# A change to a kernel

A Trainium2 kernel in raw Bass. Each change is traced through the code before it is run; then its result is given, and at the end why.

## The inputs

The reference program's inputs, by name, type and shape:

~~~text
x: float32 [6250, 256]
src: int32 [100000]
dst: int32 [100000]
L0_gnn_W_self: float32 [256, 256]
L0_gnn_W_neigh: float32 [256, 256]
L0_gnn_b: float32 [256]
L0_ffn_gamma: float32 [256]
L0_ffn_beta: float32 [256]
L0_ffn_Wr: float32 [256, 8]
L0_ffn_br: float32 [8]
L0_ffn_W1: float32 [8, 256, 512]
L0_ffn_b1: float32 [8, 512]
L0_ffn_W2: float32 [8, 512, 256]
L0_ffn_b2: float32 [8, 256]
~~~

## The kernel

This version passes the check below. Parts that the changes do not touch are left out, as marked.

~~~python
import math
from contextlib import ExitStack
import concourse.bass as bass
from concourse import mybir
P = 128
F32 = mybir.dt.float32
I32 = mybir.dt.int32
U32 = mybir.dt.uint32
ALU = mybir.AluOpType
ACT = mybir.ActivationFunctionType
AX = mybir.AxisListType
EPS = 1e-5
# ... lines 13 to 29 left out
DENSE_BLOCKS = (0, 3, 6, 9, 18, 47)
# ... lines 31 to 43 left out
BLOCK_STEPS = {"turn": (0, 0), "copy": (1, 0), "product": (2, 1), "x1": (3, 1), "root": (3, 1), "normal": (4, 2),
# ... lines 45 to 49 left out
DENSE_STEPS = {"hidden": (0, 0), "bias": (1, 0), "gelu": (1, 0), "result": (2, 1), "sum": (3, 1)}
def plan(NB, NG, NE):
# ... lines 52 to 57 left out
    block_at = {step: [] for step in BLOCK_STEPS}
    for n in range(NB):
        if n == NB - 1:
            first = NG + 1
        else:
            first = max(done_at[n] + 3, AHEAD + math.ceil(FINISH_GAP[0] * min(n, FIRST_LIST + LIST_STEP) + FINISH_GAP[1] * max(n - FIRST_LIST - LIST_STEP, 0)), block_at["turn"][-1] + 3 if n else 0)
        if n >= late:
            first = max(first, *(block_at[step][-1] - at[1] for step, at in BLOCK_STEPS.items()))
            if n == late:
                first = max(first, block_at["choose"][-1] + 1 - BLOCK_STEPS["product"][1])
        for step, at in BLOCK_STEPS.items():
            block_at[step].append(first + at[n >= late])
    placed = [n + 1 - sum(d <= n for d in DENSE_BLOCKS) for n in range(NB)]
# ... lines 71 to 76 left out
    for d, n in enumerate(DENSE_BLOCKS):
        for e in range(NE):
            at = max(at + DENSE_GAP[FIRST_LIST + LIST_STEP <= n < late], block_at["copy_normal"][n] + 1)
            runs.append((at, False, NE * d + e))
    at = 0.0
    for c, (n, upto) in enumerate(lists):
        ready = max(block_at["scatter"][n], block_at["list"][n]) + 2
# ... lines 84 to 93 left out
    dense_at = {step: [] for step in DENSE_STEPS}
    tile_at = {step: [] for step in TILE_STEPS}
    slot = 0
    for at, is_tile, i in sorted(runs):
# ... lines 98 to 102 left out
        else:
            for step, off in DENSE_STEPS.items():
                dense_at[step].append(slot + off[DENSE_BLOCKS[i // NE] >= late])
    tile_at["add"] = [max(tile_at["add"][:j + 1]) for j in range(len(tight))]
# ... lines 107 to 109 left out
    for tiles, upto in (*claimed, (lists[-1][1] - UNCLAIMED, LAST_CLAIM), (lists[-1][1], NB - 3)):
        at = max(at, tile_at["add"][tiles - 1] + 4)
        for m in range(len(merges) and merges[-1][0] + 1, upto + 1):
            if m not in DENSE_BLOCKS:
                merges.append((m, tiles, at if tiles <= lists[-2][1] and at < NG else None))
                at += 2
    return done_at, block_at, dense_at, lists, tile_at, list_of, order, merges
def build(nc, x, src, dst, w_self, w_neigh, b_gnn, gamma, beta, w_r, b_r, w1, b1, w2, b2, out):
    NP, D = x.shape
    NB = NP // P
    NT = src.shape[1]
    NG = NT // GT
    DK = D // P
    NE, _, H = w1.shape
    HK = H // P
    R = D + 1
# ... lines 126 to 128 left out
    first_of = [sum(CHUNKS[:c]) for c in range(len(CHUNKS) + 1)]
# ... lines 130 to 132 left out
    done_at, block_at, dense_at, lists, tile_at, list_of, order, merges = plan(NB, NG, NE)
    NJ = len(list_of)
    EARLY = NE * len(DENSE_BLOCKS)
    UNITS = EARLY + NJ
# ... lines 137 to 140 left out
    unit_of_dense = [order.index((False, u)) for u in range(EARLY)]
    rank = [n - sum(d < n for d in DENSE_BLOCKS) for n in range(NB)]
    for d, n in enumerate(DENSE_BLOCKS):
        assert n + 2 >= NB or dense_at["sum"][NE * d] < block_at["choose"][n + 2]
        assert d < 1 or dense_at["hidden"][NE * d - 1] <= block_at["copy_normal"][n]
    for step, of_tile in (("hidden", "hidden"), ("bias", "bias"), ("gelu", "gelu"), ("result", "result"), ("sum", "weigh")):
        slots_of = [tile_at[of_tile][i] if is_tile else dense_at[step][i] for is_tile, i in order]
        assert all(slots_of[i] < slots_of[i + 1] or order[i][0] and order[i + 1][0] and slots_of[i] == slots_of[i + 1]
                   for i in range(UNITS - 1))
    DENSE = max(block_at["router"][NB - 1], tile_at["hidden"][-1] + 1)
    END = max(tile_at["add"][-1] + 1, DENSE + NE + 1)
# ... lines 152 to 157 left out
    with ExitStack() as ctx:
# ... lines 159 to 173 left out
        agg = sb("agg", [P, NB + 1, D + 1])
# ... lines 175 to 288 left out
        hot_ready, summed, copied, moved, added = (sem(n) for n in ("hot_ready", "summed", "copied", "moved", "added"))
# ... lines 290 to 292 left out
        class Pass:
            def __init__(self, name, planned):
# ... lines 295 to 306 left out
                self.normal = one("normal")
# ... lines 308 to 349 left out
        main, again = Pass("p", True), Pass("r", False)
# ... lines 351 to 355 left out
        LAST = NB - 1
# ... lines 357 to 363 left out
        def blocks_in(t, step, ahead=0):
            return [n for n in range(NB) if block_at[step][n] - ahead == t]
        def routed_in(t, step):
            return [n for n in blocks_in(t, step) if n < LAST and n not in DENSE_BLOCKS]
        def tiles_in(t, step, ahead=0):
            return [j for j in range(NJ) if tile_at[step][j] - ahead == t]
        def early_in(t, step, ahead=0):
            return [u for u in range(EARLY) if dense_at[step][u] - ahead == t]
        def merges_in(t, ahead=0):
            return [i for i in range(STAGE_MERGES) if merges[i][2] - ahead == t]
        def merges_beside(e):
            return range(STAGE_MERGES + sum(MERGES_BESIDE[:e]), min(STAGE_MERGES + sum(MERGES_BESIDE[:e + 1]), len(merges)))
# ... lines 376 to 387 left out
        def sums_by(t):
            return sum(added_in(u) <= t for u in range(NG))
# ... lines 390 to 393 left out
        def _(sp):
            def hold(s, v):
                if isinstance(v, int) and v == 0:
                    return
                sp.wait_ge(s, v)
                if not isinstance(v, int):
                    sp.sem_inc(gate_sp, 1)
# ... lines 401 to 446 left out
            def store_dense(d):
                sp.wait_ge(d_sum, 2 * NE * (d + 1))
                sp.dma_start(nodes(out, NB - 1 - DENSE_BLOCKS[d]), x1_of(main, DENSE_BLOCKS[d])).then_inc(d_out, 16)
# ... lines 450 to 471 left out
            for t in range(END):
# ... lines 473 to 496 left out
                for u in early_in(t, "sum", -1):
                    if u % NE == NE - 1 and DENSE_BLOCKS[u // NE] < LAST - 1:
# ... lines 499 to 512 left out
            if DENSE_BLOCKS[-1] == LAST - 1:
                sp.wait_ge(added, NG)
                store_dense(len(DENSE_BLOCKS) - 1)
            for i in range(STAGE_MERGES, len(merges)):
                store_merged(i)
            sp.wait_ge(d_sum, 2 * (EARLY + NE))
# ... lines 519 to 521 left out
            sp.wait_ge(d_out, 16 * (len(DENSE_BLOCKS) + 1 + len([k for k in merge_buffer if k >= STAGE_BUFFERS])))
# ... lines 523 to 551 left out
            def hold(s, v):
                if isinstance(v, int) and v == 0:
                    return
                pool.wait_ge(s, v)
                if not isinstance(v, int):
                    pool.sem_inc(gate_pool, 1)
# ... lines 558 to 658 left out
        def _(act):
            def hold(s, v):
                if isinstance(v, int) and v == 0:
                    return
                act.wait_ge(s, v)
                if not isinstance(v, int):
                    act.sem_inc(gate_act, 1)
# ... lines 666 to 718 left out
            def second_row(S, n):
                s = S.slot(S.nth(n), XP)
                hold(S.normal, n + 1)
                act.copy(rows[s][:, 1, 0:D], rows[s][:, 0, 0:D]).then_inc(S.second, 1)
            def copy_normal(S, n):
# ... lines 724 to 728 left out
                if S.planned and n in DENSE_BLOCKS:
                    to = dense_t
                    d = DENSE_BLOCKS.index(n)
# ... lines 732 to 813 left out
        def _(pe):
            def hold(s, v):
                if isinstance(v, int) and v == 0:
                    return
                pe.wait_ge(s, v)
                if not isinstance(v, int):
                    pe.sem_inc(gate_pe, 1)
# ... lines 821 to 846 left out
            def move(t):
                pe.wait_ge(copied, t + 1)
                if t >= 1:
                    pe.wait_ge(added, t)
                pe.matmul(moved_b[:, 0:D + 1], node_hot[t % NODE_HOTS], partial[t % 2], start=True, stop=True).then_inc(moved, 1)
            issued = {"sums": 0, "normal": 0, "product": 0, "router": 0, "count": 0}
            def turn_sums(S, n, b):
                s = S.slot(n, XF)
                hold(S.normal_copied, issued["normal"] if S.planned else n)
# ... lines 856 to 858 left out
                if S.planned:
                    assert sums_by(block_at["turn"][n] - 1) > done_at[n]
                    pe.wait_ge(added, sums_by(block_at["turn"][n] - 1))
# ... lines 862 to 879 left out
            def turn_normal(S, n):
                hold(S.normal, n + 1)
                hold(S.sums_copied, issued["sums"] if S.planned else n + 1)
                issued["normal"] += 1
                turn(sums_b, rows[S.slot(S.nth(n), XP)][:, 0, :]).then_inc(S.normal_turned, 1)
            def router(S, n):
# ... lines 886 to 888 left out
                t = dense_t if S.planned and n in DENSE_BLOCKS else normal_t[S.slot(n, 2)]
# ... lines 890 to 949 left out
            def dense_hidden(e):
# ... lines 951 to 957 left out
                for c in range(HK):
                    for k in range(DK):
                        last = pe.matmul(dense_hidden_b[e % 2][:, c * P:(c + 1) * P], w1_of[w][:, k, c * P:(c + 1) * P],
                                         normal_t[LAST % 2][:, k, :], start=(k == 0), stop=(k == DK - 1))
                last.then_inc(d_hidden, 1)
            def dense_result(e):
# ... lines 964 to 966 left out
                if e >= 2:
                    pe.wait_ge(d_sum, 2 * (EARLY + e - 1))
# ... lines 969 to 972 left out
            for t in range(END):
# ... lines 974 to 979 left out
                for u in early_in(t, "hidden"):
                    if u % NE == 0:
                        pe.wait_ge(main.normal_copied, DENSE_BLOCKS[u // NE] + 1)
# ... lines 983 to 1047 left out
        def _(dve):
            def hold(s, v):
                if isinstance(v, int) and v == 0:
                    return
                dve.wait_ge(s, v)
                if not isinstance(v, int):
                    dve.sem_inc(gate_dve, 1)
# ... lines 1055 to 1165 left out
            def add_sums(t, blk):
                g = NG - 1 - t
                dve.wait_ge(moved, t + 1)
                if t:
                    dve.wait_ge(added, t)
# ... lines 1171 to 1174 left out
                last.then_inc(added, 1)
            def degrees(S, n, b):
                s = S.slot(n, 2)
                after = linker(S.c_degree, 3 * n, 3)
                if S.planned:
                    dve.wait_ge(added, sums_by(block_at["turn"][n]))
# ... lines 1181 to 1200 left out
            def normal(S, n):
# ... lines 1202 to 1209 left out
                if S.planned and n - 1 in DENSE_BLOCKS:
                    hold(S.normal_turned, n)
                dve.tensor_scalar(rows[p][:, 0, 0:D], x1, nmv[s2][:, 0:1], nscale[s2][:, 0:1],
                                  ALU.subtract, ALU.mult).then_inc(S.normal, 1)
# ... lines 1214 to 1281 left out
                after(dve.tensor_tensor(reach[:, 0:k, :], reach[:, 0:k, :], tile_d[:, :].unsqueeze(1).broadcast_to([1, k, NE]), ALU.mult))
                after(dve.tensor_reduce(list_f[:, 1, 0:k], reach[:, 0:k, :], AX.X, ALU.add))
                after(dve.scalar_tensor_tensor(out=list_f[:, 1, 0:k], in0=rows_128[:, 0:k], scalar=tile_0[:, 0:1], in1=list_f[:, 1, 0:k],
                                               op0=ALU.add, op1=ALU.add))
                dve.tensor_scalar(list_i[:, first:upto_n, 1], list_f[:, 1, 0:k], float(NE * CAP + (EMPTY - 1) * P), None, ALU.min).then_inc(S.listed, 1)
            def merge_claim(k):
                link(dve.scalar_tensor_tensor(out=fresh[:, :], in0=handed[:, :], scalar=float(P), in1=snap[:, k, :],
                                              op0=ALU.mult, op1=ALU.is_lt))
                link(dve.tensor_reduce(late[:, k:k + 1], fresh[:, :], AX.X, ALU.add))
            def share_claim():
                k = len(MERGE_CLAIMS)
                link(dve.tensor_scalar(fresh[:, :], small_b[0:1, D + 32:D + 32 + NE], float(SHARE - P), None, ALU.is_gt))
                link(dve.tensor_reduce(late[:, k:k + 1], fresh[:, :], AX.X, ALU.add))
                link(dve.tensor_scalar(full_i[:, :], snap[:, k, :], float(P - 1), None, ALU.add))
                link(dve.tensor_scalar(full_i[:, :], full_i[:, :], 7, None, ALU.arith_shift_right))
                link(dve.tensor_tensor(fresh[:, :], full_i[:, :], ahead_of_list[:, :], ALU.subtract))
                link(dve.tensor_scalar(fresh[:, :], fresh[:, :], float(lists[-1][1] - UNCLAIMED - lists[-2][1]), None, ALU.is_gt))
                link(dve.tensor_reduce(late[:, k + 1:k + 2], fresh[:, :], AX.X, ALU.add))
                link(dve.tensor_reduce(late[:, k + 2:k + 3], late[:, 0:k + 2], AX.X, ALU.add))
                dve.tensor_tensor(missed_i[:, :], late[:, k + 2:k + 3], n_missed[0:1, 1:2], ALU.add).then_inc(miss_ready, 1)
            def add_rows(i):
                k = merge_buffer[i]
                m = merge_b[k]
                after = linker(halved, i, 1)
                dve.wait_ge(taken[i % MERGE_SEMS], 32 * (i // MERGE_SEMS + 1))
                after(dve.tensor_tensor(m[:, 0:D], m[:, 0:D], m[:, D:2 * D], ALU.add))
                dve.tensor_tensor(m[:, 0:D], m[:, 0:D], x1_of(main, merges[i][0]), ALU.add).then_inc(merged, 1)
            def expert(j):
                return load_values(mybir.EngineType.DVE, list_i[0:1, bass.ds(j, 1), 0], NE - 1, **unchecked)[0]
            def hidden_bias(S, u, e):
                hold(S.result, S.freed(u, 2))
                hold(S.hidden, u + 1)
                dve.tensor_tensor(hid[S.slot(u, 2)], hidden_b[:, :].rearrange("p (k t) -> p k t", k=HK),
                                  b1_sb[:, bass.ds(e, 1), :].rearrange("p o k -> p (o k)").unsqueeze(2).broadcast_to([P, HK, P]),
                                  ALU.add).then_inc(S.biased, 1)
            def weighted(S, j, e):
                y = y_out[S.slot(j, XY)]
                after = linker(S.c_y, j, 1)
                tiles_put(hold, S, S.freed(j, XY))
                hold(S.result, S.unit(j) + 1)
                after(dve.tensor_tensor(y[:, :], result_b[:, 0:D], b2_sb[:, bass.ds(e, 1), :].rearrange("p o d -> p (o d)"),
                                        ALU.add))
                dve.tensor_scalar(y[:, :], y[:, :], row[S.slot(j, XR)][:, D:D + 1], None, ALU.mult).then_inc(S.y_set, 1)
            dense_hidden_b, dense_result_b = (hidden_b, bank[0]), (result_b, bank[1])
            def dense_shares(n, first):
                s = n % 2
                dve.wait_ge(main.chosen, n + 1)
                dve.wait_ge(main.shared, n + 1)
                after = linker(d_share, first, 3)
                after(dve.scalar_tensor_tensor(out=two_shares[:, :], in0=signs[:, :], scalar=share[s][:, 0:1], in1=half[:, :],
                                               op0=ALU.mult, op1=ALU.add))
                after(dve.tensor_scalar(spread[0][:, :], choice[s][:, 0, :], two_shares[:, 0:1], None, ALU.mult))
                after(dve.scalar_tensor_tensor(out=spread[1][:, :], in0=choice[s][:, 1, :], scalar=two_shares[:, 1:2],
                                               in1=spread[0][:, :], op0=ALU.mult, op1=ALU.add))
            def early_sum(u):
                y, e = x1_of(main, DENSE_BLOCKS[u // NE]), u % NE
                if u:
                    dve.wait_ge(d_sum, 2 * u)
                dve.scalar_tensor_tensor(out=y, in0=b2_sb[:, e, :], scalar=spread[1][:, e:e + 1], in1=y,
                                         op0=ALU.mult, op1=ALU.add).then_inc(d_sum, 1)
                dve.wait_ge(d_sum, 2 * u + 1)
                dve.wait_ge(main.result, unit_of_dense[u] + 1)
                dve.scalar_tensor_tensor(out=y, in0=result_b[:, 0:D], scalar=spread[1][:, e:e + 1], in1=y,
                                         op0=ALU.mult, op1=ALU.add).then_inc(d_sum, 1)
            def dense_bias(e):
                if e == 0:
                    dve.wait_ge(main.result, UNITS)
                if e >= 2:
                    dve.wait_ge(d_result, e - 1)
                dve.wait_ge(d_hidden, e + 1)
                dve.tensor_tensor(hid[e % 2], dense_hidden_b[e % 2][:, :].rearrange("p (k t) -> p k t", k=HK),
                                  b1_sb[:, e, :].unsqueeze(2).broadcast_to([P, HK, P]), ALU.add).then_inc(d_biased, 1)
            def dense_sum(e):
                y = x1_of(main, LAST)
                dve.wait_ge(d_sum, 2 * (EARLY + e))
                dve.scalar_tensor_tensor(out=y, in0=b2_sb[:, e, :], scalar=spread[1][:, e:e + 1], in1=y,
                                         op0=ALU.mult, op1=ALU.add).then_inc(d_sum, 1)
                dve.wait_ge(d_sum, 2 * (EARLY + e) + 1)
                dve.wait_ge(d_result, e + 1)
                dve.scalar_tensor_tensor(out=y, in0=dense_result_b[e % 2][:, 0:D], scalar=spread[1][:, e:e + 1], in1=y,
# ... lines 1362 to 1368 stand in the diff
            of_tile, window_of = {}, {}
            for t in range(END):
                if t == NG:
                    group_sums(NG)
                if t >= 2 and (t - 2) % GS == 0 and t - 2 < NG:
                    g = NG - 1 - (t - 2)
                    windows = load_values(mybir.EngineType.DVE, block_i[0:1, g - GS + 1:g + 1], NB - 1, **unchecked)
                    for i in range(GS):
                        window_of[t - 2 + i] = windows[GS - 1 - i]
                if t < NG:
                    if t + 2 < RAW:
                        raw_moments(t + 2)
                    if t + 2 < NG:
                        one_hots(t + 2)
                    if t + 2 < RAW:
                        raw_scales(t + 2)
                if t == 3:
                    claims()
                if t == 5:
                    dve.wait_ge(ramp_products, 2)
                    link(dve.tensor_copy(n_missed[0:1, 1:2], small_b[0:1, 2 * D - 1:2 * D]))
                for n in blocks_in(t, "normal"):
                    normal(main, n)
                for u in early_in(t, "bias"):
                    if u == 0:
                        dve.wait_ge(w2_in, 16 * (HK + 2))
                    hidden_bias(main, unit_of_dense[u], u % NE)
                for j in tiles_in(t, "bias"):
                    if j == 0:
                        dve.wait_ge(w2_in, 16 * (HK + 2))
# ... lines 1399 to 1404 stand in the diff
                        hand_out(main, c, lists[c - 1][1] if c else 0, lists[c][1], c == len(lists) - 1)
                        if n in [n for n, m in MERGE_CLAIMS]:
                            merge_claim([n for n, m in MERGE_CLAIMS].index(n))
                if t == block_at["list"][NB - 3] + 4:
                    share_claim()
                for n in routed_in(t, "slots"):
                    slots(main, n, NB - 1 - n)
                for n in blocks_in(t, "choose"):
                    choose(main, n)
                for e in dense_in(t):
                    dense_bias(e)
                    if e == 0:
                        dense_shares(LAST, 3 * len(DENSE_BLOCKS))
                for e in dense_in(t - 1):
                    dense_sum(e)
                    for i in merges_beside(e):
                        add_rows(i)
                for n in blocks_in(t, "x1"):
                    x1_sums(main, n)
                for u in early_in(t, "sum"):
# ... lines 1425 to 1436 stand in the diff
                    degrees(main, n, NB - 1 - n)
                for i in merges_in(t):
                    add_rows(i)
            for i in range(STAGE_MERGES + sum(MERGES_BESIDE), len(merges)):
                add_rows(i)
            n_miss = dve.value_load(missed_i[0:1, 0:1], min_val=0, max_val=2 * NT * P)
            with dve.If(n_miss > 0):
                dve.wait_ge(dst_in, 32)
                dve.tensor_copy(target[:, :], dst_i[:, :])
                for b in range(NB):
                    last = dve.memset(agg[:, b, :], 0.0)
                last.then_inc(m_add, 1)
                dve.wait_ge(m_add, 2)
                with dve.Fori(0, NT) as t:
                    with dve.Fori(0, NB) as w:
                        dve.wait_ge(m_sum, NB * t + w + 1)
                        dve.tensor_scalar(onehot[:, 0, 0, :], iota[:, :], target[:, bass.ds(t, 1)], None,
                                          ALU.is_equal).then_inc(m_hot, 1)
                        dve.wait_ge(m_hot, NB * t + w + 1)
                        m = target[:, bass.ds(t, 1)]
                        dve.tensor_scalar(m, m, float(-P), None, ALU.add)
                        dve.wait_ge(m_sum, NB * t + w + 2)
                        a = agg[:, bass.ds(w, 1), :].rearrange("p o d -> p (o d)")
                        dve.tensor_tensor(a, a, bank[0][:, 0:D + 1], ALU.add).then_inc(m_add, 1)
                        dve.wait_ge(m_add, NB * t + w + 3)
                dve.memset(placed_so_far[:, :], 0.0)
                dve.tensor_scalar(caps[:, :], caps[:, :], float(CAP // SHARE), None, ALU.mult)
                dve.memset(handed[:, :], 0.0).then_inc(edges_done, 1)
                dve.wait_ge(edges_done, 1)
                def finish_again(n):
                    degrees(again, n, n)
                    x1_sums(again, n)
                    normal(again, n)
                    choose(again, n)
                    slots(again, n, n)
                def tile_again(j):
                    e = expert(j)
                    hidden_bias(again, j, e)
                    weighted(again, j, e)
                finish_again(0)
                with dve.Fori(1, NB) as n:
                    finish_again(n)
                hand_out(again, 0, 0, NJ_ALL, True)
                dve.wait_ge(again.listed, 1)
                tile_again(0)
                with dve.Fori(1, NJ_ALL) as j:
                    tile_again(j)
                def merge_again(n):
                    hold(m_gathered, n * 32 + (16 * NT + 32))
                    dve.tensor_tensor(again_b[:, 0:D], again_b[:, 0:D], again_b[:, D:2 * D], ALU.add).then_inc(halved, 1)
                    hold(halved, n + (len(merges) + 1))
                    dve.tensor_tensor(again_b[:, 0:D], again_b[:, 0:D], x1_of(again, n), ALU.add).then_inc(merged, 1)
                merge_again(0)
                with dve.Fori(1, NB) as n:
                    merge_again(n)
def kernel(x, src, dst, L0_gnn_W_self, L0_gnn_W_neigh, L0_gnn_b, L0_ffn_gamma, L0_ffn_beta, L0_ffn_Wr, L0_ffn_br,
           L0_ffn_W1, L0_ffn_b1, L0_ffn_W2, L0_ffn_b2):
    import numpy as np
    import concourse.bacc as bacc
    from concourse.bass_utils import run_bass_kernel_spmd
    n, d = x.shape
    lc = LC * P
    n_pad = -(-n // lc) * lc
    e_pad = -(-len(src) // (P * GT * GS)) * (P * GT * GS)
    def columns(a, fill):
        whole = np.full(e_pad, fill, a.dtype)
        whole[:len(a)] = a
        return np.ascontiguousarray(whole.reshape(-1, P).T)
    x_pad = np.zeros((n_pad, d), x.dtype)
    x_pad[:n] = x
    arrays = {
        "x": x_pad, "src": columns(np.asarray(src), 0), "dst": columns(np.asarray(dst), n_pad - 1),
        "w_self": L0_gnn_W_self, "w_neigh": L0_gnn_W_neigh, "b_gnn": np.reshape(L0_gnn_b, (1, -1)),
        "gamma": np.reshape(L0_ffn_gamma, (-1, P)).T, "beta": np.reshape(L0_ffn_beta, (-1, P)).T,
        "w_r": L0_ffn_Wr, "b_r": np.reshape(L0_ffn_br, (1, -1)),
        "w1": L0_ffn_W1, "b1": np.reshape(L0_ffn_b1, (len(L0_ffn_b1), -1, P)).transpose(2, 0, 1), "w2": L0_ffn_W2, "b2": np.reshape(L0_ffn_b2, (1, -1)),
    }
    nc = bacc.Bacc("TRN2", target_bir_lowering=False, num_devices=1)
    feeds, args = {}, {}
    for name, a in arrays.items():
# ... lines 1517 to 1523 left out
~~~

## The check

Each version is built for the chip and then run in the instruction-level simulator with its race detector on. The run must end, and the outputs must be finite and agree with the reference within bounds. A version can fail by a data race, a semaphore race, a deadlock, NaN or inf, wrong values, a read of memory that it has not written, or a refusal by the build. The simulator fills memory that was never written with NaN and refuses most reads of bytes that still belong to an earlier tile.

## Change 1, to the kernel above

~~~diff
--- before.py
+++ after.py
@@ -1362,7 +1362,7 @@
                                          op0=ALU.mult, op1=ALU.add).then_inc(d_sum, 1)
             def group_sums(t):
                 hold(main.sums_turned, len([n for n in range(LAST) if block_at["turn"][n] <= t]))
-                beside = [u for u in range(EARLY) if DENSE_BLOCKS[u // NE] == LAST - 1 and dense_at["sum"][u] <= t]
+                beside = [u for u in range(EARLY) if DENSE_BLOCKS[u // NE] == LAST - 1 and dense_at["sum"][u] < t + (t > NG)]
                 if beside:
                     dve.wait_ge(d_sum, 2 * (beside[-1] + 1))
                 add_sums(t - 2, window_of.pop(t - 2))
@@ -1399,6 +1399,8 @@
                     dve.wait_ge(main.listed, list_of[j] + 1)
                     of_tile[j] = expert(j)
                     hidden_bias(main, main.unit(j), of_tile[j])
+                if 2 <= t < NG:
+                    group_sums(t)
                 for n in blocks_in(t, "list"):
                     if n in list_at:
                         c = list_at[n]
@@ -1425,12 +1427,10 @@
                     if u % NE == 0:
                         dense_shares(DENSE_BLOCKS[u // NE], 3 * (u // NE))
                     if DENSE_BLOCKS[u // NE] == LAST - 1:
-                        dve.wait_ge(added, sums_by(t - 1))
+                        dve.wait_ge(added, sums_by(t) if t < NG else NG - 1 if t == NG else NG)
                     early_sum(u)
                 for j in tiles_in(t, "weigh"):
                     weighted(main, j, of_tile.pop(j))
-                if 2 <= t < NG:
-                    group_sums(t)
                 if t == NG:
                     group_sums(NG + 1)
                 for n in blocks_in(t, "turn"):
~~~

### Trace

1. The hunks in order.
   - `group_sums`: the filter on `beside` goes from `dense_at["sum"][u] <= t` to `< t + (t > NG)`, which changes the value of the `d_sum` wait.
   - `group_sums(t)` for `2 <= t < NG` is inserted after the tile bias work and ahead of list, slots, choose, x1 and early sum. It touches `sums_turned`, `d_sum`, `moved`, `added`, `moved_b` and `agg`.
   - In the early sums of block `LAST - 1`, the `added` wait goes from `sums_by(t - 1)` to `sums_by(t)`, `NG - 1` or `NG`.
   - The old call after `weighted` is removed. `group_sums(NG + 1)` stays.

2. Number of group calls. Slots 2 to NG-1 give `add_sums(0..NG-3)`, the head of slot NG gives NG-2, and the call with NG+1 gives NG-1. That is NG increments of `added`, each index once and in order. After slot t<NG the count is t-1. `dve.wait_ge(added, t)` inside `add_sums` still names the previous increment.

3. Is `window_of.pop(t - 2)` filled in time? Its load stands at the head of slot t, when `(t - 2) % GS == 0`. At t=2 it fills keys 0..GS-1 before the moved call pops 0. At a middle slot the key comes from the same or an earlier load. No key is popped early.

4. Can the `d_sum` wait name an early sum that is not yet issued? For t<NG the call now precedes `early_sum` of slot t, and `< t` leaves exactly those units out. At t=NG the call is at the slot head, and `< NG` again names only issued sums. At argument NG+1 the filter is `< NG + 2`, the same set as the old `<= NG + 1`. That call sits in slot NG after its early sums, so a unit at NG+1 would block it, but the old code had the same wait in the same place and ran. The old head call at NG also waited for sums `<= NG`, so no such unit of this block sits at NG either. The sets hold.

5. Can the new `added` wait block its own queue? `degrees` waits for `sums_by(block_at["turn"][n])` in its own slot, after that slot's group sum, which fits `sums_by(t)` = t-1 (`added_in` is left out). For t<NG the moved call has already issued that increment. At NG the head call has issued NG-1 of them, and later slots have NG. Every value is reachable. The raised threshold also matches the new predecessor: `early_sum` in slot t now follows `add_sums(t-2)`, and the old threshold t-2 would have left that pair without a wait. The Trainium skill's VectorE page says a same-engine read after write is not safe by DRAIN, so the raise is needed and present.

6. Does the opposite direction still hold? An early sum in slot t is followed by `group_sums(t+1)`, whose filter `< t+1` includes it. The wait of `2 * (beside[-1] + 1)` covers its second increment. Order is kept.

7. Could the earlier place make a cycle? `group_sums(t)` needs `sums_turned` for turns up to t and `moved >= t-1`. The printed `turn_sums` waits for `normal_copied` and `added >= sums_by(turn - 1)`, which is t-2 and was issued in slot t-1. `move(t-2)` waits for `copied` and `added >= t-2`. The `normal` of slot t and both bias steps still precede the call, as do the one-hots. A cycle would need the PE or ACT queue, or one that they wait for, before these turns or moves, to wait for a list, slots, choose, x1, sum or weigh of the same slot. Order inside those queues' slots is left out, so no such wait is shown.

8. `x1_sums` now follows the group sum of its slot. For late blocks turn is +0 and x1 is +1, so `degrees` covers adds only through the turn slot. Does x1 write `agg` bytes that the new preceding add touches? The bodies of `x1_sums` and `x1_of` are left out, so a missing wait there is possible but not shown. `turn_sums` asserts `sums_by(turn - 1) > done_at[n]`, so the block's planned additions end before its turn.

9. `degrees` and `add_rows` in a slot came after the group sum before and still do. Operands and shapes are unchanged.

10. Weighing: the counts, both `d_sum` directions and the `added` thresholds agree with the new order. The riskiest new access is `early_sum` on block `LAST - 1` right behind `add_sums`, closed by `dve.wait_ge(added, sums_by(t) ...)`. What remains is a same-slot cycle or an x1 overlap in unprinted lines. The forecast is a pass.

Verdict before the run: it passes the check (chance of passing: 66 in 100).

### Result

The version failed with a data race.

~~~text
RaceCondition: Single-core race (core 0)
WRITE(agg) without proper synchronization with prior op READ(agg) which is DVE instruction #2559, but this WRITE is only synchronized with DVE instructions through #2558.
Prior Instruction I-27182 : DVE TensorScalarPtr wait:S[p_scattered5]>=192 out=[dt.float32@rows5_set:[[514, 128], [1, 256]]] in=[dt.float32@agg_set+514:[[12850, 128], [1, 256]], dt.float32@nmv0_set:[[2, 128], [1, 1]], dt.float32@nscale0_set:[[1, 128], [1, 1]]] op0=AluOpType.subtract reverse0=False op1=AluOpType.mult reverse1=False apply_transpose=False is_tensor_scalar_addr=False is_scalar_tensor_tensor=False is_tensor_tensor_scan=False negate_second_output=False  update:S[p_normal]++1
Current Instruction I-27214 : DVE TensorScalarPtr out=[dt.float32@agg_set:R[DVE_tmp_27212][[12850, 128], [1, 257]]] in=[dt.float32@bank1_set:[[512, 128], [1, 257]], dt.float32@in_second_set+34:[[196, 128], [1, 1]], dt.float32@agg_set:R[DVE_tmp_27212][[12850, 128], [1, 257]]] op0=AluOpType.mult reverse0=False op1=AluOpType.add reverse1=False apply_transpose=False is_tensor_scalar_addr=False is_scalar_tensor_tensor=True is_tensor_tensor_scan=False negate_second_output=False  update:S[added]++1
~~~

## Trying a fix

The message names a write-after-read on `agg`. I-27182 is the last `tensor_scalar` of `normal`: it reads one block's x1 at `agg` offset 514 and increments `p_normal`. I-27214 is the register-addressed addition of `add_sums`. The read is #2559; the write's waits reach only #2558. The inserted `group_sums(t)` puts the addition behind `normal` and ahead of choose, x1 and weigh, whose waits likely covered that read before. `added`, `moved` and `sums_turned` need not imply the newest `p_normal`. A repair can wait, in `group_sums`, for every normal already issued: through slot t below NG, below NG at its head, through NG for NG + 1. As a caution, `merged` reads and other blocks' early sums from the slot before, and `x1_sums`, now right behind an addition, get waits too.

~~~diff
--- before.py
+++ after.py
@@ -1363,5 +1363,7 @@
             def group_sums(t):
                 hold(main.sums_turned, len([n for n in range(LAST) if block_at["turn"][n] <= t]))
-                beside = [u for u in range(EARLY) if DENSE_BLOCKS[u // NE] == LAST - 1 and dense_at["sum"][u] < t + (t > NG)]
+                hold(main.normal, len([n for n in range(NB) if block_at["normal"][n] < t + (t < NG)]))
+                hold(merged, len([i for i in range(STAGE_MERGES) if merges[i][2] < min(t, NG)]))
+                beside = [u for u in range(EARLY) if dense_at["sum"][u] < t + (t > NG)]
                 if beside:
                     dve.wait_ge(d_sum, 2 * (beside[-1] + 1))
@@ -1423,4 +1425,5 @@
                         add_rows(i)
                 for n in blocks_in(t, "x1"):
+                    dve.wait_ge(added, sums_by(t) if t < NG else NG - 1 if t == NG else NG)
                     x1_sums(main, n)
                 for u in early_in(t, "sum"):
~~~

The wait on `main.normal` reaches the increment of the reported read, so the addition is ordered after it. Every new count names work already issued on the Vector queue: normals by slot, merges before the slot, early sums before the slot, and the additions ahead of x1. None should block its own queue. The risk is an unprinted reader of `agg` or a cycle in left-out slot order; a pass is more likely than not. Chance of passing: 76 in 100.

The patched version passed the check.

The run confirms that the patched version closes the reported race; it was not run on a chip. By its printed line `hold(main.normal, ...)` orders the reported pair, and the group sum keeps its earlier place. The `merged` wait, the wider `beside` and the `added` wait before `x1_sums` rest on left-out lines and answer no message. These three may order more than is needed.

## Why change 1 failed

A write that may reach the bytes of an earlier read must be ordered after that read, on the same engine too. The message asks this of the pair on `agg`, and no wait of the write covered the read in `normal`. Before the change choose, x1, early sums and `weighted` stood between the two, and likely one of their waits carried completion of `normal`; the exact one is not printed.

Harm on a chip is unclear. The stale reads that the VectorE page measures are reads after a write, and the reported pair is a write after a read. The assertion in `turn_sums` also puts the planned additions to a block before its turn, so the printed code does not show that the reported addition changes the values that `normal` reads.

The trace in hindsight. Step 7 noted that "The `normal` of slot t and both bias steps still precede the call", but used this only to look for a cycle. It never asked what now orders the read in `normal` before the write in `add_sums`. Step 8 raised the `agg` overlap for `x1_sums` alone, and only as an access after the sum. The assumption was that steps staying ahead of the call need no check, although the blocks between them and the call had gone.

The printed code showed enough to raise the question, though the body of `x1_of` is left out. The `beside` wait suggests that `x1_of` data and the sums share memory. `normal` takes `x1` as input and signals `S.normal`, and neither `group_sums` nor any printed line of `add_sums` waited on it until the patched version.

Step 5 cited the read-after-write rule and applied it to `early_sum` only. Step 6 says of "An early sum" that order is kept, but its filter names only units of block `LAST - 1`; for other blocks it shows no order. Step 10 named that pair as the riskiest access, and its list of what remains left out `normal` and `add_sums`. The counts in steps 2 to 4 hold.

To carry over. When a write at a register offset moves earlier on its queue, list the same-engine reads and writes ahead of it whose bytes it may reach, and name the wait that orders each, since the waits of the instructions it skipped no longer stand before it.
